# A change to a kernel

A Trainium2 kernel in raw Bass. Each change is traced through the code before it is run; then its result is given, and at the end why.

## The inputs

From the reference program:

~~~python
kernel_name = 'mk_perceiver_d1_seqx_r2_258c3a'
~~~

The reference program's inputs, by name, type and shape:

~~~text
x: float32 [16, 64, 512]
ctx_1024: float32 [16, 1601, 512]
mask_BxSxS2_ik1: int32 [16, 64, 1601]
L0_xattn_gamma: float32 [512]
L0_xattn_beta: float32 [512]
L0_attn_W_qkv: float32 [1536, 512]
L0_attn_W_out: float32 [512, 512]
L0_ffn_router_w: float32 [8, 512]
L0_ffn_expert_w1: float32 [8, 2048, 512]
L0_ffn_expert_w2: float32 [8, 512, 2048]
~~~

## The kernel

This version passes the check below. Parts that the changes do not touch are left out, as marked.

~~~python
from contextlib import ExitStack
import concourse.bass as bass
from concourse import mybir
ALU = mybir.AluOpType
ACT = mybir.ActivationFunctionType
AX = mybir.AxisListType
F32 = mybir.dt.float32
F32R = mybir.dt.float32r
I32 = mybir.dt.int32
P = 128
BATCH, SEQ, D = 16, 64, 512
T = 1601
TILES = BATCH * SEQ // P
KC = D // P
BLK = 512
CHUNKS = -(-T // P)
T_REST = T - (CHUNKS - 1) * P
NBLK = -(-T // BLK)
EXPERTS, FFN = 8, 2048
FB = FFN // BLK
FC = FFN // P
WB, WBLK = 2 * FB, KC * BLK
TOP_K = 2
TOKENS = TILES * P
SLOTS = (TOP_K * TOKENS + EXPERTS * (P - 1)) // P
ROOM = TOKENS // P
PLACES = EXPERTS * ROOM + 1
SCALE = float(D) ** -0.5
EPS = 1e-5
MASKED = -9000000000000000.0
LIMIT = 2.0 ** 53
HUGE = 3.0e38
GUESS = float(0x5F3759DF)
NEWTON = 3
C_ID, C_TRI, C_ONE, C_ME, C_SPARE, C_EXP = 0, P, 2 * P, 3 * P, 3 * P + 1, 3 * P + 2
C_ROOM = C_EXP + EXPERTS
C_SLOT = C_ROOM + EXPERTS
C_END = C_SLOT + SLOTS * EXPERTS
LOADED_TURNED = 1
SUM_ORDER = [NBLK - 1] + list(range(LOADED_TURNED, NBLK - 1)) + list(range(LOADED_TURNED))
TURN_ORDER = [NBLK - 1] + list(range(LOADED_TURNED, NBLK - 1))
FILLS_BLK = {b: 2 * KC if b < NBLK - 1 else 2 for b in TURN_ORDER}
FIRST_FILL = {b: 1 + sum(FILLS_BLK[c] for c in TURN_ORDER[:n]) for n, b in enumerate(TURN_ORDER)}
QK_FILLS = 1 + sum(FILLS_BLK.values())
P_FILLS = -(-CHUNKS // 4)
FILLS = QK_FILLS + P_FILLS
BANKS = 3
def by_act(r):
    return r % 3 != 2
def upto(r, act):
    return sum(by_act(x) == act for x in range(r + 1))
# ... lines 52 to 57 left out
def filled_at(j, r):
    return count_at(j, r, QK_FILLS, FILLS, r + 1)
def copied_at(j, r):
    act = by_act(r)
    return act, count_at(j, r, upto(QK_FILLS - 1, act), upto(FILLS - 1, act), upto(r, act))
# ... lines 63 to 70 left out
class Steps:
    def __init__(self, engine, semaphore):
        self.engine, self.semaphore, self.before, self.n = engine, semaphore, 0, 0
    def then_next(self, instruction):
        instruction.then_inc(self.semaphore, 1)
        self.n += 1
        self.engine.wait_ge(self.semaphore, self.before + self.n)
    def enter(self, turn, per_turn):
        self.start = self.before + self.n
        self.before, self.n, self.per_turn = turn * per_turn + self.start, 0, per_turn
    def leave(self, turns):
        assert self.n == self.per_turn, self.n
        self.before, self.n = self.start + turns * self.per_turn, 0
def build(nc, x, ctx_in, ctx_turned, mask, gamma, beta, w_qkv, w_out, w_router, w1, w2, consts, acc):
    tokens_x = nc.dram_tensor("tokens_x", (TOKENS + P, D), F32, kind="Internal").ap()
    slots_m = nc.dram_tensor("slots_m", (PLACES * P, 2), F32, kind="Internal").ap()
    with ExitStack() as stack:
        def sb(name, shape, dt=F32):
            return stack.enter_context(nc.sbuf_tensor(name, shape, dt))
        def sem(name):
            return stack.enter_context(nc.semaphore(name))
        res = sb("res", [P, TILES * D])
        cst = sb("cst", [P, C_END])
        small = sb("small", [P, 64])
        route = sb("route", [P, 1100])
        zeros = sb("zeros", [P, D])
        nobody = sb("nobody", [P, PLACES, 2])
        with nc.sbuf_tensor("arena", [P, 44358 + 2 * KC * T_REST], F32) as arena:
            pass
        with nc.sbuf_tensor("before_w", [P, 13312], F32), nc.sbuf_tensor("w_raw_space", [P, WB, WBLK], F32) as w_raw_space:
            pass
        low_space = sb("low_space", [P, 12288], F32R)
        rows_space = sb("rows_space", [P, 2 * D])
        w_low = sb("w_low", [P, WB, WBLK], F32R)
        h_parts = sb("h_parts", [P, 2, FC, P], F32R)
        hid = sb("hid", [P, FFN])
        yb_space = sb("yb_space", [P, 2 * D])
        sb("gap", [P, 384])
        mid_space = sb("mid_space", [P, 6144], F32R)
        def view(at, *dims):
            n = 1
            for d in dims:
                n *= d
            a = arena[:, at:at + n]
            if len(dims) == 2:
                a = a.rearrange("p (a b) -> p a b", a=dims[0])
            if len(dims) == 3:
                a = a.rearrange("p (a b c) -> p a b c", a=dims[0], b=dims[1])
            return a
        ident = cst[:, C_ID:C_ID + P]
        before_me = cst[:, C_TRI:C_TRI + P]
# ... lines 122 to 126 left out
        slot_no = cst[:, C_SLOT:C_END].rearrange("p (s e) -> p s e", e=EXPERTS)
        ctxb = [view(i * 2 * CHUNKS * D, 2, CHUNKS, D) for i in range(2)]
        ctxT = [view(26624 + i * 4096, 2, KC, BLK) for i in range(2)]
        ctxT_rest = view(44358, 2, KC, T_REST)
        mask_sb = arena[:, 34816:34816 + T].bitcast(I32)
        bound = arena[:, 36418:36418 + T]
        prob = arena[:, 38020:38020 + T]
        probT = view(39622, CHUNKS, P)
        xqT = [view(41286 + i * D, KC, P) for i in range(2)]
        xq = arena[:, 42310:42310 + D]
        att = arena[:, 42822:42822 + D]
        gam = arena[:, 43334:43334 + D]
        bet = arena[:, 43846:43846 + D]
        wqkv_sb = view(0, 3, KC, D)
        wo_sb = view(6144, KC, D)
        rw_sb = view(12288, KC, EXPERTS)
        SELF = 29696
        xn = [arena[:, SELF + i * D:SELF + (i + 1) * D] for i in range(2)]
        xnT = [view(SELF + (2 + i) * D, KC, P) for i in range(2)]
        qT = [view(SELF + (4 + i) * D, KC, P) for i in range(2)]
        kT = [view(SELF + (6 + i) * D, KC, P) for i in range(2)]
        vv = [arena[:, SELF + (8 + i) * D:SELF + (9 + i) * D] for i in range(2)]
        xr = [arena[:, SELF + (10 + i) * D:SELF + (11 + i) * D] for i in range(2)]
        cT = view(SELF + 12 * D, KC, P)
        xrT = view(SELF + 13 * D, KC, P)
        pr = [arena[:, SELF + 14 * D + i * P:SELF + 14 * D + (i + 1) * P] for i in range(2)]
        prT = arena[:, SELF + 14 * D + 2 * P:SELF + 14 * D + 3 * P]
        xg = [rows_space[:, i * D:(i + 1) * D] for i in range(2)]
        yb = [yb_space[:, i * D:(i + 1) * D] for i in range(2)]
        def flat(tensor, at_):
            return tensor[:, at_:at_ + WBLK]
        w_raw = [w_raw_space[:, b, :] for b in range(WB)]
        w_high = ([flat(low_space, 8192 + b * WBLK) for b in range(2)] + [flat(mid_space, b * WBLK) for b in range(3)]
                  + [flat(low_space, b * WBLK) for b in range(3)])
        xT_parts = [[low_space[:, 6144 + (2 * i + part) * D:6144 + (2 * i + part + 1) * D]
                     .rearrange("p (k t) -> p k t", k=KC) for part in range(2)] for i in range(2)]
        stats, mv, rstd = small[:, 0:6], small[:, 6:8], small[:, 8:9]
        var, half = small[:, 9:10], small[:, 18:19]
# ... lines 165 to 176 left out
        best, low, posf, token = rt(TOP_K), rt(1), rt(1), rt(1)
# ... lines 178 to 189 left out
        ps = stack.enter_context(nc.psum_tensor("ps", [P, 8 * BLK], F32))
        def bank(i, n=1):
            return ps[:, i * BLK:(i + n) * BLK]
        x_in, x1_in, x_rest_in, cst_in, gb_in = sem("x_in"), sem("x1_in"), sem("x_rest_in"), sem("cst_in"), sem("gb_in")
        ctx_here = [[sem(f"ctx_here{i}_{b}") for b in range(NBLK)] for i in range(2)]
# ... lines 195 to 198 left out
        filled = sem("filled")
        copied = {True: sem("copied_by_act"), False: sem("copied_by_dve")}
        scored = sem("scored")
        bound_ready = sem("bound_ready")
        masked = sem("masked")
        negtop_ready = sem("negtop_ready")
        exp_done = sem("exp_done")
        pv_block = sem("pv_block")
        att_read = sem("att_read")
        att_ready = sem("att_ready")
        res1 = sem("res1")
        w_in, zero_set, zero_out = sem("w_in"), sem("zero_set"), sem("zero_out")
        pr_clear = sem("pr_clear")
        xn_ready = sem("xn_ready")
        t1_done, t1_copied = sem("t1_done"), sem("t1_copied")
        q_done, q_copied = sem("q_done"), sem("q_copied")
        k_done, k_copied = sem("k_done"), sem("k_copied")
        v_done, v_copied = sem("v_done"), sem("v_copied")
        s_done, top_ready, e_done, pr_ready = sem("s_done"), sem("top_ready"), sem("e_done"), sem("pr_ready")
        pt_done, pt_copied = sem("pt_done"), sem("pt_copied")
        ct_done, ct_copied = sem("ct_done"), sem("ct_copied")
        o_done, res2 = sem("o_done"), sem("res2")
        xn2_ready = sem("xn2_ready")
        t2_done, t2_copied = sem("t2_done"), sem("t2_copied")
# ... lines 223 to 240 left out
        def in_use(eng):
            return eng.value_load(used[0:1, :], min_val=EXPERTS, max_val=SLOTS)
        def load_block(eng, e, b):
            w, n = (w1, b) if b < FB else (w2, b - FB)
            eng.dma_start(w_raw[b], w[bass.ds(e, 1), :, n * WBLK:(n + 1) * WBLK].rearrange("o p n -> p (o n)")
                          ).then_inc(raw_here[b], 16)
        def tile_of(j):
            return res[:, bass.ds(j * D, D)]
        def carry_waits(dve):
            dve.memset(small[:, 20:21], 0.0)
        def carry_pool_waits(pool, own, column=22):
# ... lines 252 to 278 left out
        def _(sp):
            def load_ctx(p, par, blks=SUM_ORDER):
                for blk in blks:
                    if not (isinstance(p, int) and p < 2):
                        sp.wait_ge(pv_block, p * NBLK + (SUM_ORDER.index(blk) + 1 - 2 * NBLK))
                        if blk == 0:
                            sp.wait_ge(bound_ready, p)
                            load_mask(p)
                    for b in range(2):
                        src = ctx_in[bass.ds(2 * p + b, 1), :, :]
                        if blk < NBLK - 1:
                            sp.dma_start(ctxb[par][:, b, 4 * blk:4 * blk + 4, :],
                                         src[:, blk * BLK:(blk + 1) * BLK, :].rearrange("o (c p) d -> p (o c) d", p=P)
                                         ).then_inc(ctx_here[par][blk], 16)
                        else:
                            sp.dma_start(ctxb[par][0:T_REST, b, CHUNKS - 1, :],
                                         src[:, (CHUNKS - 1) * P:T, :].rearrange("o p d -> p (o d)")
                                         ).then_inc(ctx_here[par][blk], 16)
            def load_turned(p, blk):
                if not (isinstance(p, int) and p == 0):
                    sp.wait_ge(scored, p * NBLK - 1)
                for b in range(2):
                    sp.dma_start(ctxT[blk][:, b, :, :],
                                 ctx_turned[bass.ds(2 * p + b, 1), :, LOADED_TURNED - 1 - blk, :, :]
                                 .rearrange("o p k n -> p (o k) n")).then_inc(ctxT_here[blk], 16)
            def load_mask(p):
                sp.dma_start(mask_sb, mask[bass.ds(p * P, P), :]).then_inc(mask_in, 16)
# ... lines 306 to 323 left out
            load_ctx(1, 1, [0])
            with sp.Fori(1, TILES // 2) as h:
                for par in range(2):
                    p = h * 2 + par
                    load_turned(p, 0)
                    load_ctx(p, par)
            sp.wait_ge(pv_block, NBLK * (TILES - 1))
            sp.dma_start(wqkv_sb, w_qkv.rearrange("p (j k h) -> p j k h", j=3, k=KC)).then_inc(w_in, 16)
            sp.dma_start(wo_sb, w_out.rearrange("p (k h) -> p k h", k=KC)).then_inc(w_in, 16)
            sp.dma_start(rw_sb, w_router.rearrange("p (k e) -> p k e", k=KC)).then_inc(w_in, 16)
            sp.wait_ge(zero_set, 2)
            sp.dma_start(slots_m.rearrange("(s p) d -> p s d", p=P), nobody[:]).then_inc(zero_out, 16)
            sp.dma_start(tokens_x[TOKENS:TOKENS + P, :], zeros[:]).then_inc(zero_out, 16)
            sp.dma_start(acc[TOKENS:TOKENS + P, :], zeros[:]).then_inc(acc_set, 16)
            sp.wait_ge(pv_block, NBLK * TILES)
            for b in range(WB):
                load_block(sp, 0, b)
            with sp.Fori(0, TILES // 2) as h:
                for par in range(2):
                    t = h * 2 + par
# ... lines 344 to 351 left out
        def _(pool):
# ... lines 353 to 394 left out
            def fetch(i, h, par):
# ... lines 396 to 401 left out
                pool.wait_ge(m_here[par], h * 16 + 16)
                carry_pool_waits(pool, rows, 27)
                pool.indirect_dma_start(
                    out=xg[par], out_offset=None, in_=tokens_x,
# ... lines 406 to 408 left out
            def keep(par):
                pool.tensor_copy(gm[par].bitcast(I32), ahead[par].bitcast(I32)).then_inc(gate_ready, 1)
# ... lines 411 to 418 left out
            def slot(i, h, par):
                static = isinstance(i, int)
                if not static or i + 2 < SLOTS:
                    with pool.If(in_use(pool) > i + 1):
                        fetch(i + 2, h + 1, par)
                with pool.If(in_use(pool) > i):
                    add(i, h, par)
                if not static or i + 2 < SLOTS:
                    with pool.If(in_use(pool) > i + 1):
                        keep(par)
# ... lines 429 to 448 left out
        def _(pe):
# ... lines 450 to 508 left out
            def pv(j, h, par):
                pe.wait_ge(exp_done, j + 1)
                for n, blk in enumerate(SUM_ORDER):
                    o = open_fill(j, QK_FILLS + n)
                    for c in range(4 * blk, min(4 * blk + 4, CHUNKS)):
                        m = P if c < CHUNKS - 1 else T_REST
                        mm = pe.transpose(o[0:m, (c % 4) * P:(c % 4 + 1) * P], prob[:, c * P:c * P + m], ident)
                    mm.then_inc(filled, 1)
                if not (isinstance(j, int) and j == 0):
                    pe.wait_ge(att_read, j)
                for n, blk in enumerate(SUM_ORDER):
                    act, count = copied_at(j, QK_FILLS + n)
                    pe.wait_ge(copied[act], count)
                    if blk < LOADED_TURNED:
                        pe.wait_ge(ctx_here[par][blk], h * 32 + 32)
                    chunks = range(4 * blk, min(4 * blk + 4, CHUNKS))
                    for c in chunks:
                        m = P if c < CHUNKS - 1 else T_REST
                        for b in range(2):
                            mm = pe.matmul(att_ps[64 * b:64 * b + 64, :], probT[0:m, c, 64 * b:64 * b + 64],
                                           ctxb[par][0:m, b, c, :], start=(n == 0 and c == chunks[0]),
                                           stop=(n == NBLK - 1 and c == chunks[-1]))
                    mm.then_inc(pv_block, 1)
            pe.wait_ge(cst_in, 16)
            qk(0, 0, 0, -1)
            qk(1, 0, 1, 0)
            pv(0, 0, 0)
            with pe.Fori(0, TILES // 2 - 1) as h:
                for par in range(2):
                    j = h * 2 + (1 + par)
                    qk(j + 1, h + 1, par, j)
                    pv(j, h + par, 1 - par)
            pv(TILES - 1, TILES // 2 - 1, 1)
            S, TB, QB, KB, VB, MB, CB, OB = (bank(n) for n in range(8))
            def turn_first(j, par):
                pe.wait_ge(xn_ready, j + 1)
                for k in range(KC):
                    mm = pe.transpose(TB[:, k * P:(k + 1) * P], xn[par][:, k * P:(k + 1) * P], ident)
                mm.then_inc(t1_done, 1)
            def project(j, par, which, dst, copied_out, done, hcs=range(KC)):
                if 0 in hcs:
                    pe.wait_ge(t1_copied, j + 1)
                    if not isinstance(j, int) or j >= 1:
                        pe.wait_ge(copied_out, j)
                for hc in hcs:
                    for k in range(KC):
                        mm = pe.matmul(dst[:, hc * P:(hc + 1) * P], wqkv_sb[:, which, k, hc * P:(hc + 1) * P],
                                       xnT[par][:, k, :], start=(k == 0), stop=(k == KC - 1))
                if KC - 1 in hcs:
                    mm.then_inc(done, 1)
            def values(j, par):
                if not isinstance(j, int) or j >= 1:
                    pe.wait_ge(v_copied, j)
                for k in range(KC):
                    mm = pe.matmul(VB, xnT[par][:, k, :], wqkv_sb[:, 2, k, :], start=(k == 0), stop=(k == KC - 1))
                mm.then_inc(v_done, 1)
            def own_scores(j, par):
                pe.wait_ge(q_copied, j + 1)
                pe.wait_ge(k_copied, j + 1)
                if not isinstance(j, int) or j >= 1:
                    pe.wait_ge(e_done, j)
                if not isinstance(j, int):
                    pe.wait_ge(picked, j - 1)
                elif j >= 3:
                    pe.wait_ge(pos_ready, j - 2)
                for k in range(KC):
                    mm = pe.matmul(S[:, 0:P], qT[par][:, k, :], kT[par][:, k, :], start=(k == 0), stop=(k == KC - 1))
                mm.then_inc(s_done, 1)
# ... lines 577 to 579 left out
            def weigh(j, par):
                pe.wait_ge(pt_copied, j + 1)
                pe.wait_ge(v_copied, j + 1)
                if not isinstance(j, int) or j >= 1:
                    pe.wait_ge(ct_copied, j)
                for hc in range(KC):
                    mm = pe.matmul(CB[:, hc * P:(hc + 1) * P], vv[par][:, hc * P:(hc + 1) * P], prT,
                                   start=True, stop=True)
                mm.then_inc(ct_done, 1)
            def project_out(j):
                pe.wait_ge(ct_copied, j + 1)
                if not isinstance(j, int) or j >= 1:
                    pe.wait_ge(res2, j)
                for hc in range(KC):
                    mm = pe.matmul(OB, cT[:, hc, :], wo_sb[:, hc, :], start=(hc == 0), stop=(hc == KC - 1))
                mm.then_inc(o_done, 1)
            def turn_second(j, par, first):
                pe.wait_ge(xn2_ready, j + 1)
                pe.wait_ge(t1_copied, first)
                for k in range(KC):
                    mm = pe.transpose(TB[:, k * P:(k + 1) * P], xr[par][:, k * P:(k + 1) * P], ident)
                mm.then_inc(t2_done, 1)
# ... lines 602 to 607 left out
            def ranks(j, par):
                pe.wait_ge(picked, j + 1)
                pe.matmul(S[:, P:P + EXPERTS], before_me, both[par], start=True, stop=False)
                pe.matmul(S[:, P:P + EXPERTS], ones, cum[par], start=False, stop=True).then_inc(rank_done, 1)
            def tile_step(j, par, front, back, back2, late=False):
                if front:
                    turn_first(j + 1, 1 - par)
                own_scores(j, par)
                if front:
                    project(j + 1, 1 - par, 0, QB, q_copied, q_done)
                    project(j + 1, 1 - par, 1, KB, k_copied, k_done, range(2))
                if back:
                    turn_second(j - 1, 1 - par, j + 2 if front else TILES)
                turn_probs(j, par)
                if front:
                    project(j + 1, 1 - par, 1, KB, k_copied, k_done, range(2, KC))
                weigh(j, par)
                if back2:
                    ranks(j - 2, par)
                if back:
                    router(j - 1)
                if late:
                    project_out(j)
                if front:
                    values(j + 1, 1 - par)
                if not late:
                    project_out(j)
            pe.wait_ge(w_in, 48)
            turn_first(0, 0)
            project(0, 0, 0, QB, q_copied, q_done)
            project(0, 0, 1, KB, k_copied, k_done)
            values(0, 0)
            pe.wait_ge(att_read, TILES)
            tile_step(0, 0, True, False, False)
            tile_step(1, 1, True, True, False)
            with pe.Fori(1, TILES // 2 - 1) as h:
                for par in range(2):
                    tile_step(h * 2 + par, par, True, True, True)
            tile_step(TILES - 2, 0, True, True, True, late=True)
            tile_step(TILES - 1, 1, False, True, True)
            pe.wait_ge(pos_ready, TILES - 2)
            ranks(TILES - 2, 0)
# ... lines 650 to 652 left out
            ranks(TILES - 1, 1)
            pe.matmul(bank(6)[:, 0:EXPERTS], ones, cum[TILES % 2], start=True, stop=True).then_inc(count_done, 1)
            UB, HB, YB, XB = [bank(0), bank(1), bank(2)], [bank(3), bank(4)], [bank(5), bank(6)], bank(7)
            def turn_x(i, h, par):
                pe.wait_ge(x_here[par], h * 16 + 16)
                if not isinstance(i, int) or i >= 1:
                    pe.wait_ge(x_ready, i)
                for k in range(KC):
                    mm = pe.transpose(XB[:, k * P:(k + 1) * P], xg[par][:, k * P:(k + 1) * P], ident)
                mm.then_inc(x_turned, 1)
            def product(out, rows, b, k, start, stop):
                high, low = w_high[b][:, k * BLK:(k + 1) * BLK], w_low[:, b, k * BLK:(k + 1) * BLK]
                pe.matmul(out, rows[0], high, start=start, stop=False)
                pe.matmul(out, rows[0], low, start=False, stop=False)
                return pe.matmul(out, rows[1], high, start=False, stop=stop)
            def up(i, e, par, f):
                pe.wait_ge(w_ready, e * WB + (f + 1))
                if not (isinstance(i, int) and i == 0 and f < 3):
                    pe.wait_ge(gelu_done, i * FB + (f - 2))
                for k in range(KC):
                    mm = product(UB[f % 3], [part[:, k, :] for part in xT_parts[par]], f, k, k == 0, k == KC - 1)
                mm.then_inc(up_done, 1)
            def turn_h(i, f):
                pe.wait_ge(gelu_done, i * FB + (f + 1))
                if not (isinstance(i, int) and i == 0 and f < 2):
                    pe.wait_ge(h_ready, i * FB + (f - 1))
                for c in range(4):
                    mm = pe.transpose(HB[f % 2][:, c * P:(c + 1) * P], hid[:, f * BLK + c * P:f * BLK + (c + 1) * P], ident)
                mm.then_inc(h_turned, 1)
            def down(i, e, par, f):
                pe.wait_ge(h_ready, i * FB + (f + 1))
                pe.wait_ge(w_ready, e * WB + (FB + f + 1))
                for c in range(4):
                    mm = product(YB[par], [h_parts[:, part, 4 * f + c, :] for part in range(2)], FB + f, c,
                                 f == 0 and c == 0, f == FB - 1 and c == 3)
                mm.then_inc(down_done, 1)
            def slot(i, h, par, last=False):
                e = 0 if isinstance(i, int) and i == 0 else pe.value_load(
                    slot_e[0:1, bass.ds(i, 1)], min_val=0, max_val=EXPERTS - 1)
                pe.wait_ge(x_ready, i + 1)
                up(i, e, par, 0)
                up(i, e, par, 1)
                turn_h(i, 0)
                up(i, e, par, 2)
                turn_h(i, 1)
                up(i, e, par, 3)
                turn_h(i, 2)
                if not isinstance(i, int) or i >= 2:
                    pe.wait_ge(y_ready, i - 1)
                down(i, e, par, 0)
                down(i, e, par, 1)
                turn_h(i, 3)
                if not last:
                    turn_x(i + 1, h + par, 1 - par)
                down(i, e, par, 2)
                down(i, e, par, 3)
# ... lines 709 to 719 left out
        def _(act):
# ... lines 721 to 739 left out
            p_copies(0)
            with act.Fori(0, TILES // 2 - 1) as h:
                for par in range(2):
                    j = h * 2 + (1 + par)
# ... lines 744 to 747 left out
            p_copies(TILES - 1)
            def copy_t1(j, par):
                act.wait_ge(t1_done, j + 1)
                if not isinstance(j, int) or j >= 2:
                    act.wait_ge(v_done, j - 1)
                act.copy(xnT[par], bank(1).rearrange("p (k t) -> p k t", k=KC)).then_inc(t1_copied, 1)
            def copy_qkv(j, par):
                for n, (done, copied_out, dst) in enumerate(((q_done, q_copied, qT), (k_done, k_copied, kT),
                                                             (v_done, v_copied, vv))):
                    act.wait_ge(done, j + 1)
                    if not isinstance(j, int) or j >= 2:
                        act.wait_ge(s_done if n < 2 else ct_done, j - 1)
                    src = bank(2 + n)
                    if n < 2:
                        src = src.rearrange("p (k t) -> p k t", k=KC)
                    act.copy(dst[par], src).then_inc(copied_out, 1)
            def own_exps(j, par):
                act.wait_ge(top_ready, j + 1)
                for b in range(2):
                    q = slice(64 * b, 64 * b + 64)
                    e = nc.scalar.activation(pr[par][q, 64 * b:64 * b + 64], bank(0)[q, 64 * b:64 * b + 64], ACT.Exp,
                                             bias=negtop[q, par:par + 1], scale=SCALE,
                                             accum_out=rowsum[q, par:par + 1])
                e.then_inc(e_done, 1)
            def gate_exp(j, par):
                act.wait_ge(picked, j + 1)
                nc.scalar.activation(ratio[par], ratio[par], ACT.Exp).then_inc(ratio_ready, 1)
            copy_t1(0, 0)
            copy_qkv(0, 0)
            act.wait_ge(pr_clear, 2)
            copy_t1(1, 1)
            own_exps(0, 0)
            copy_qkv(1, 1)
            copy_t1(2, 0)
            own_exps(1, 1)
            copy_qkv(2, 0)
            with act.Fori(1, TILES // 2 - 1) as h:
                for par in range(2):
                    j = h * 2 + par
# ... lines 787 to 797 left out
            def split_high(e, b):
                act.wait_ge(raw_here[b], e * 16 + 16)
                act.copy(w_high[b], w_raw[b]).then_inc(w_high_ready, 1)
            def expert(i):
                return act.value_load(slot_e[0:1, bass.ds(i, 1)], min_val=0, max_val=EXPERTS - 1)
            def gelu(i, f):
                act.wait_ge(up_done, i * FB + (f + 1))
                if not (isinstance(i, int) and i == 0):
                    act.wait_ge(h_turned, i * FB + (f - FB + 1))
                nc.scalar.activation(hid[:, f * BLK:(f + 1) * BLK], bank(f % 3), ACT.Gelu).then_inc(gelu_done, 1)
            def high_h(i, f):
                act.wait_ge(h_turned, i * FB + (f + 1))
                if not (isinstance(i, int) and i == 0):
                    act.wait_ge(down_done, i * FB + (f - FB + 1))
                act.copy(h_parts[:, 0, 4 * f:4 * f + 4, :], bank(3 + f % 2).rearrange("p (c t) -> p c t", c=4)
                         ).then_inc(h_high_ready, 1)
            def high_x(i, par):
                act.wait_ge(x_turned, i + 1)
                act.copy(xT_parts[par][0], bank(7).rearrange("p (k t) -> p k t", k=KC)).then_inc(x_high_ready, 1)
            def slot(i, par, last=False):
                static = isinstance(i, int)
                e = 0 if static and i == 0 else expert(i)
                first = None if static and i == 0 else (e > expert(i - 1))
                after = None if last else expert(i + 1)
                def if_first(b):
                    if first is None:
                        split_high(e, b)
                    else:
                        with act.If(first):
                            split_high(e, b)
                gelu(i, 0)
                if_first(5)
                gelu(i, 1)
                if not last:
                    with act.If(after > e):
                        load_block(act, after, 0)
                        load_block(act, after, 1)
                high_h(i, 0)
                if_first(6)
                gelu(i, 2)
                high_h(i, 1)
                if_first(7)
                if not last:
                    with act.If(after > e):
                        load_block(act, after, 2)
                        split_high(after, 0)
                gelu(i, 3)
                high_h(i, 2)
                if not last:
                    with act.If(after > e):
                        load_block(act, after, 3)
                        split_high(after, 1)
                        act.wait_ge(down_done, i * FB + 1)
                        load_block(act, after, 4)
                high_h(i, 3)
                if not last:
                    high_x(i + 1, 1 - par)
                    with act.If(after > e):
                        for b in range(5, WB):
                            act.wait_ge(down_done, i * FB + (b - FB + 1))
                            load_block(act, after, b)
                            split_high(after, b - 3)
            for b in range(2):
                split_high(0, b)
            gate_exp(TILES - 2, 0)
            gate_exp(TILES - 1, 1)
            act.wait_ge(res1, TILES)
            for b in range(2, 5):
                split_high(0, b)
            nc.scalar.activation(small[:, 26:27], half, ACT.Gelu)
            act.wait_ge(o_done, TILES)
            high_x(0, 0)
            act.wait_ge(slot_ready, 1)
            slot(0, 0)
            slot(1, 1)
            with act.Fori(1, SLOTS // 2) as h:
                for par in range(2):
                    with act.If(in_use(act) > h * 2 + par):
# ... lines 876 to 879 left out
        def _(dve):
# ... lines 881 to 884 left out
            def rsqrt_step(v):
# ... lines 886 to 888 left out
                own.then_next(dve.tensor_tensor(rstd, rstd, half, ALU.mult))
            def moments(src):
                carry_waits(dve)
                own.then_next(dve.bn_stats(stats, src))
                carry_waits(dve)
                own.then_next(dve.bn_aggr(mv, stats))
            NORM = 2 + 2 + 3 * NEWTON
            def normalize(dst, src):
                moments(src)
                rsqrt_start(var, mv[:, 1:2])
                for _ in range(NEWTON):
                    rsqrt_step(var)
                return dve.tensor_scalar(dst, src, mv[:, 0:1], rstd, ALU.subtract, ALU.mult)
            def queries(p):
                if not isinstance(p, int) or p >= 1:
                    dve.wait_ge(filled, filled_at(p - 2 if not isinstance(p, int) or p > 1 else -1, 0))
                normalize(xq, tile_of(p)).then_inc(xq_ready, 1)
            def softmax(j, par):
# ... lines 907 to 916 left out
            def attended(j, par):
                dve.wait_ge(pv_block, j * NBLK + NBLK)
                own.then_next(dve.reciprocal(inv, rowsum[:, par:par + 1]))
                if not isinstance(j, int) or j >= 1:
                    dve.wait_ge(res1, j)
                dve.tensor_scalar(att, bank(7), inv, None, ALU.mult).then_inc(att_read, 1)
                dve.wait_ge(att_read, j + 1)
            def attended_norm(part):
                if part == 0:
                    moments(att)
                if part == 1:
                    rsqrt_start(var, mv[:, 1:2])
                if 2 <= part < 2 + NEWTON:
                    rsqrt_step(var)
                if part == 2 + NEWTON:
                    dve.tensor_scalar(att, att, mv[:, 0:1], rstd, ALU.subtract, ALU.mult).then_inc(att_ready, 1)
            def copies(j, p, par, rs):
                for r in rs:
                    if not by_act(r):
                        dve.wait_ge(filled, filled_at(j, r))
                        place(dve, j, p, par, r).then_inc(copied[False], 1)
            dve.wait_ge(x_in, 16)
            queries(0)
# ... lines 940 to 970 left out
            def first_norm(j, par):
                dve.wait_ge(res1, j + 1)
                if not isinstance(j, int) or j >= 2:
                    dve.wait_ge(t1_done, j - 1)
                normalize(xn[par], tile_of(j)).then_inc(xn_ready, 1)
            def tops(j, par):
                dve.wait_ge(s_done, j + 1)
                for b in range(2):
                    q = slice(64 * b, 64 * b + 64)
                    own.then_next(dve.tensor_reduce(top[q, :], bank(0)[q, 64 * b:64 * b + 64], AX.X, ALU.max))
                dve.tensor_scalar(negtop[:, par:par + 1], top, -SCALE, None, ALU.mult).then_inc(top_ready, 1)
            def probs(j, par):
                dve.wait_ge(e_done, j + 1)
                own.then_next(dve.reciprocal(inv, rowsum[:, par:par + 1]))
                dve.tensor_scalar(pr[par], pr[par], inv, None, ALU.mult).then_inc(pr_ready, 1)
            def copy_pt(j):
                dve.wait_ge(pt_done, j + 1)
                if not isinstance(j, int) or j >= 1:
                    dve.wait_ge(ct_done, j)
                dve.tensor_copy(prT, bank(5)[:, 0:P]).then_inc(pt_copied, 1)
            def copy_ct(j):
                dve.wait_ge(ct_done, j + 1)
                if not isinstance(j, int) or j >= 1:
                    dve.wait_ge(o_done, j)
                dve.tensor_copy(cT, bank(6).rearrange("p (k t) -> p k t", k=KC)).then_inc(ct_copied, 1)
            def copy_t2(j):
                dve.wait_ge(t2_done, j + 1)
                if not isinstance(j, int) or j >= 1:
                    dve.wait_ge(r_done, j)
                dve.tensor_copy(xrT, bank(1).rearrange("p (k t) -> p k t", k=KC)).then_inc(t2_copied, 1)
            def route_first(j, par):
                dve.wait_ge(r_done, j + 1)
                own.then_next(dve.tensor_copy(logit, bank(5)[:, P:P + EXPERTS]))
                src = logit
                for n in range(TOP_K):
                    own.then_next(dve.tensor_reduce(best[:, n:n + 1], src, AX.X, ALU.max))
                    own.then_next(dve.tensor_scalar(tmp, src, best[:, n:n + 1], -100.0, ALU.is_equal, ALU.mult))
                    own.then_next(dve.tensor_tensor(tmp, tmp, expert_no, ALU.add))
                    own.then_next(dve.tensor_reduce(low, tmp, AX.X, ALU.min))
                    own.then_next(dve.tensor_scalar(pick[par][n], tmp, low, None, ALU.is_equal))
                    if n == 0:
                        own.then_next(dve.scalar_tensor_tensor(out=logit2, in0=pick[par][0], scalar=-HUGE, in1=logit,
# ... lines 1013 to 1017 left out
            FIRST_STEPS = 1 + 5 * TOP_K + 1 + 2
            def route_second(j, par):
                dve.wait_ge(places_free, j + 1)
                dve.wait_ge(rank_done, j + 1)
                own.then_next(dve.tensor_tensor(rank, bank(0)[:, P:P + EXPERTS], room_at, ALU.add))
                for n in range(TOP_K):
                    own.then_next(dve.tensor_tensor(tmp, pick[par][n], rank, ALU.mult))
                    own.then_next(dve.tensor_reduce(posf, tmp, AX.X, ALU.add))
                    own.then_next(dve.tensor_copy(pos[par][:, n:n + 1], posf))
                    own.then_next(dve.tensor_copy(meta_i[par][:, n, 1:2], token))
                dve.wait_ge(ratio_ready, j + 1)
                own.then_next(dve.tensor_scalar(low, ratio[par], 1.0, None, ALU.add))
                own.then_next(dve.reciprocal(meta[par][:, 0, 0:1], low))
                own.then_next(dve.tensor_tensor(meta[par][:, 1, 0:1], ratio[par], meta[par][:, 0, 0:1], ALU.mult))
                dve.tensor_scalar(token, token, float(P), None, ALU.add).then_inc(pos_ready, 1)
                dve.wait_ge(pos_ready, j + 1)
            SECOND_STEPS = 1 + 4 * TOP_K + 3
            def second_norm(j, h, par):
                dve.wait_ge(o_done, j + 1)
                dve.tensor_tensor(tile_of(j), bank(7), tile_of(j), ALU.add).then_inc(res2, 1)
                dve.wait_ge(res2, j + 1)
                if not isinstance(j, int) or j >= 2:
                    dve.wait_ge(x_out[par], h * 16)
                normalize(xr[par], tile_of(j)).then_inc(xn2_ready, 1)
            def tile_step(j, h, par, front, back, back2, late=False):
                tops(j, par)
                probs(j, par)
                if back:
                    copy_t2(j - 1)
                copy_pt(j)
                if front:
                    first_norm(j + 2, par)
                copy_ct(j)
                if back2:
                    route_second(j - 2, par)
                if late:
                    second_norm(j, h, par)
                if back:
                    route_first(j - 1, 1 - par)
                if not late:
                    second_norm(j, h, par)
            own.then_next(dve.memset(cum[0], 0.0))
            own.then_next(dve.tensor_copy(token, me))
            first_norm(0, 0)
            first_norm(1, 1)
            attended(TILES - 1, 1)
            for part in range(3 + NEWTON):
                attended_norm(part)
            tile_step(0, 0, 0, True, False, False)
            tile_step(1, 0, 1, True, True, False)
            with dve.Fori(1, TILES // 2 - 1) as h:
                own.enter(h - 1, 2 * (2 + 1 + 2 * NORM + FIRST_STEPS + SECOND_STEPS))
                for par in range(2):
                    tile_step(h * 2 + par, h, par, True, True, True)
                own.leave(TILES // 2 - 2)
            for j in range(TILES - 2, TILES):
                tile_step(j, j // 2, j % 2, False, True, True, late=(j == TILES - 2))
            copy_t2(TILES - 1)
            route_second(TILES - 2, 0)
            route_first(TILES - 1, 1)
            def split_low(e, b):
                dve.wait_ge(w_high_ready, e * WB + (b + 1))
                dve.tensor_tensor(w_low[:, b, :], w_raw[b], w_high[b].bitcast(F32), ALU.subtract).then_inc(w_ready, 1)
            def low_x(i, par):
                dve.wait_ge(x_high_ready, i + 1)
                dve.tensor_tensor(xT_parts[par][1], bank(7).rearrange("p (k t) -> p k t", k=KC),
                                  xT_parts[par][0].bitcast(F32), ALU.subtract).then_inc(x_ready, 1)
            route_second(TILES - 1, 1)
            split_low(0, 0)
# ... lines 1087 to 1107 left out
            def low_h(i, f):
                dve.wait_ge(h_high_ready, i * FB + (f + 1))
                chunks = slice(4 * f, 4 * f + 4)
                dve.tensor_tensor(h_parts[:, 1, chunks, :], bank(3 + f % 2).rearrange("p (c t) -> p c t", c=4),
                                  h_parts[:, 0, chunks, :].bitcast(F32), ALU.subtract).then_inc(h_ready, 1)
            def copy_y(i, h, par):
                dve.wait_ge(down_done, i * FB + FB)
                if not isinstance(i, int) or i >= 2:
                    dve.wait_ge(added[par], h * 16)
                dve.wait_ge(gate_ready, i + 1)
                dve.tensor_scalar(yb[par], bank(5 + par), gm[par][:, 0:1], None, ALU.mult).then_inc(y_ready, 1)
            def expert(i):
                return dve.value_load(slot_e[0:1, bass.ds(i, 1)], min_val=0, max_val=EXPERTS - 1)
            def slot(i, h, par, last=False):
                static = isinstance(i, int)
                e = 0 if static and i == 0 else expert(i)
                first = None if static and i == 0 else (e > expert(i - 1))
                after = None if last else expert(i + 1)
                def if_first(b):
                    if first is None:
                        split_low(e, b)
                    else:
                        with dve.If(first):
                            split_low(e, b)
                def if_after(*blocks):
                    if not last:
                        with dve.If(after > e):
                            for b in blocks:
                                split_low(after, b)
                if_first(5)
                low_h(i, 0)
                if_first(6)
                low_h(i, 1)
                if_first(7)
                if_after(0)
                low_h(i, 2)
                if_after(1)
                low_h(i, 3)
                if not last:
                    low_x(i + 1, 1 - par)
                if_after(2, 3, 4)
                copy_y(i, h, par)
# ... lines 1150 to 1160 left out
def kernel(x, ctx_1024, mask_BxSxS2_ik1, L0_xattn_gamma, L0_xattn_beta, L0_attn_W_qkv, L0_attn_W_out,
# ... lines 1162 to 1192 left out
    args = [nc.dram_tensor(k, v.shape, mybir.dt.from_np(v.dtype), kind="ExternalInput").ap() for k, v in a.items()]
    out = nc.dram_tensor("out_0", (TOKENS + P, D), F32, kind="ExternalOutput").ap()
# ... lines 1195 to 1198 left out
~~~

## The check

Each version is built for the chip and then run in the instruction-level simulator with its race detector on. The run must end, and the outputs must be finite and agree with the reference within bounds. A version can fail by a data race, a semaphore race, a deadlock, NaN or inf, wrong values, a read of memory that it has not written, or a refusal by the build. The simulator fills memory that was never written with NaN and refuses most reads of bytes that still belong to an earlier tile. The race detector takes semaphore waits and drains, with what follows from them, as order. Queue order serves between TensorE's matmuls and transposes, except in the row-tile case below; on another engine it does not order a compute instruction's write after an earlier compute instruction's read, whatever the distance. It also counts as data races, when nothing orders them, two engines on one PSUM bank and 32-partition quadrant, reads included; two matmuls from different row tiles of one tiling mode into one bank and quadrant; and two Pool instructions in which different Q7 cores both read or both write the same 16 partitions, the cores being counted from each operand's start partition. A wait on an engine's compute instruction covers its earlier compute instructions. Most reads of SBUF or PSUM bytes last written under another tensor's name are refused, padding included.

## Change 1, to the kernel above

~~~diff
--- before.py
+++ after.py
@@ -97,6 +97,17 @@
         nobody = sb("nobody", [P, PLACES, 2])
         with nc.sbuf_tensor("arena", [P, 44358 + 2 * KC * T_REST], F32) as arena:
             pass
+        with ExitStack() as given_back:
+            def lay(name, shape, dt):
+                return given_back.enter_context(nc.sbuf_tensor(name, shape, dt))
+            lay("before_vo", [P, 4096], F32)
+            with nc.sbuf_tensor("vo_raw", [P, 2, WBLK], F32) as vo_raw:
+                pass
+            vo_low = lay("vo_low", [P, 2, WBLK], F32R)
+            vo_high = lay("vo_high", [P, 2, WBLK], F32R)
+            lay("before_parts", [P, 37248 - 12288], F32)
+            xn_parts = lay("xn_parts", [P, 2, 2, KC, P], F32R)
+            c_parts = lay("c_parts", [P, 2, KC, P], F32R)
         with nc.sbuf_tensor("before_w", [P, 13312], F32), nc.sbuf_tensor("w_raw_space", [P, WB, WBLK], F32) as w_raw_space:
             pass
         low_space = sb("low_space", [P, 12288], F32R)
@@ -137,8 +148,7 @@
         att = arena[:, 42822:42822 + D]
         gam = arena[:, 43334:43334 + D]
         bet = arena[:, 43846:43846 + D]
-        wqkv_sb = view(0, 3, KC, D)
-        wo_sb = view(6144, KC, D)
+        wqk_sb = view(0, 2, KC, D)
         rw_sb = view(12288, KC, EXPERTS)
         SELF = 29696
         xn = [arena[:, SELF + i * D:SELF + (i + 1) * D] for i in range(2)]
@@ -147,7 +157,6 @@
         kT = [view(SELF + (6 + i) * D, KC, P) for i in range(2)]
         vv = [arena[:, SELF + (8 + i) * D:SELF + (9 + i) * D] for i in range(2)]
         xr = [arena[:, SELF + (10 + i) * D:SELF + (11 + i) * D] for i in range(2)]
-        cT = view(SELF + 12 * D, KC, P)
         xrT = view(SELF + 13 * D, KC, P)
         pr = [arena[:, SELF + 14 * D + i * P:SELF + 14 * D + (i + 1) * P] for i in range(2)]
         prT = arena[:, SELF + 14 * D + 2 * P:SELF + 14 * D + 3 * P]
@@ -207,6 +216,9 @@
         att_read = sem("att_read")
         att_ready = sem("att_ready")
         res1 = sem("res1")
+        vo_in = [sem(f"vo_in{i}") for i in range(2)]
+        vo_high_ready, vo_ready = sem("vo_high_ready"), sem("vo_ready")
+        xn_high_ready, xn_parts_ready = sem("xn_high_ready"), sem("xn_parts_ready")
         w_in, zero_set, zero_out = sem("w_in"), sem("zero_set"), sem("zero_out")
         pr_clear = sem("pr_clear")
         xn_ready = sem("xn_ready")
@@ -328,8 +340,9 @@
                     load_turned(p, 0)
                     load_ctx(p, par)
             sp.wait_ge(pv_block, NBLK * (TILES - 1))
-            sp.dma_start(wqkv_sb, w_qkv.rearrange("p (j k h) -> p j k h", j=3, k=KC)).then_inc(w_in, 16)
-            sp.dma_start(wo_sb, w_out.rearrange("p (k h) -> p k h", k=KC)).then_inc(w_in, 16)
+            sp.dma_start(wqk_sb, w_qkv[:, 0:2 * WBLK].rearrange("p (j k h) -> p j k h", j=2, k=KC)).then_inc(w_in, 16)
+            sp.dma_start(vo_raw[:, 0, :], w_qkv[:, 2 * WBLK:]).then_inc(vo_in[0], 16)
+            sp.dma_start(vo_raw[:, 1, :], w_out).then_inc(vo_in[1], 16)
             sp.dma_start(rw_sb, w_router.rearrange("p (k e) -> p k e", k=KC)).then_inc(w_in, 16)
             sp.wait_ge(zero_set, 2)
             sp.dma_start(slots_m.rearrange("(s p) d -> p s d", p=P), nobody[:]).then_inc(zero_out, 16)
@@ -540,6 +553,11 @@
                     pv(j, h + par, 1 - par)
             pv(TILES - 1, TILES // 2 - 1, 1)
             S, TB, QB, KB, VB, MB, CB, OB = (bank(n) for n in range(8))
+            def product(out, rows, high, low, k, start, stop):
+                high, low = high[:, k * BLK:(k + 1) * BLK], low[:, k * BLK:(k + 1) * BLK]
+                pe.matmul(out, rows[0], high, start=start, stop=False)
+                pe.matmul(out, rows[0], low, start=False, stop=False)
+                return pe.matmul(out, rows[1], high, start=False, stop=stop)
             def turn_first(j, par):
                 pe.wait_ge(xn_ready, j + 1)
                 for k in range(KC):
@@ -552,15 +570,19 @@
                         pe.wait_ge(copied_out, j)
                 for hc in hcs:
                     for k in range(KC):
-                        mm = pe.matmul(dst[:, hc * P:(hc + 1) * P], wqkv_sb[:, which, k, hc * P:(hc + 1) * P],
+                        mm = pe.matmul(dst[:, hc * P:(hc + 1) * P], wqk_sb[:, which, k, hc * P:(hc + 1) * P],
                                        xnT[par][:, k, :], start=(k == 0), stop=(k == KC - 1))
                 if KC - 1 in hcs:
                     mm.then_inc(done, 1)
             def values(j, par):
                 if not isinstance(j, int) or j >= 1:
                     pe.wait_ge(v_copied, j)
+                if isinstance(j, int) and j == 0:
+                    pe.wait_ge(vo_ready, 1)
+                pe.wait_ge(xn_parts_ready, j + 1)
                 for k in range(KC):
-                    mm = pe.matmul(VB, xnT[par][:, k, :], wqkv_sb[:, 2, k, :], start=(k == 0), stop=(k == KC - 1))
+                    mm = product(VB, [xn_parts[:, par, part, k, :] for part in range(2)], vo_high[:, 0, :],
+                                 vo_low[:, 0, :], k, k == 0, k == KC - 1)
                 mm.then_inc(v_done, 1)
             def own_scores(j, par):
                 pe.wait_ge(q_copied, j + 1)
@@ -590,8 +612,11 @@
                 pe.wait_ge(ct_copied, j + 1)
                 if not isinstance(j, int) or j >= 1:
                     pe.wait_ge(res2, j)
+                else:
+                    pe.wait_ge(vo_ready, 2)
                 for hc in range(KC):
-                    mm = pe.matmul(OB, cT[:, hc, :], wo_sb[:, hc, :], start=(hc == 0), stop=(hc == KC - 1))
+                    mm = product(OB, [c_parts[:, part, hc, :] for part in range(2)], vo_high[:, 1, :], vo_low[:, 1, :],
+                                 hc, hc == 0, hc == KC - 1)
                 mm.then_inc(o_done, 1)
             def turn_second(j, par, first):
                 pe.wait_ge(xn2_ready, j + 1)
@@ -660,17 +685,13 @@
                 for k in range(KC):
                     mm = pe.transpose(XB[:, k * P:(k + 1) * P], xg[par][:, k * P:(k + 1) * P], ident)
                 mm.then_inc(x_turned, 1)
-            def product(out, rows, b, k, start, stop):
-                high, low = w_high[b][:, k * BLK:(k + 1) * BLK], w_low[:, b, k * BLK:(k + 1) * BLK]
-                pe.matmul(out, rows[0], high, start=start, stop=False)
-                pe.matmul(out, rows[0], low, start=False, stop=False)
-                return pe.matmul(out, rows[1], high, start=False, stop=stop)
             def up(i, e, par, f):
                 pe.wait_ge(w_ready, e * WB + (f + 1))
                 if not (isinstance(i, int) and i == 0 and f < 3):
                     pe.wait_ge(gelu_done, i * FB + (f - 2))
                 for k in range(KC):
-                    mm = product(UB[f % 3], [part[:, k, :] for part in xT_parts[par]], f, k, k == 0, k == KC - 1)
+                    mm = product(UB[f % 3], [part[:, k, :] for part in xT_parts[par]], w_high[f],
+                                 w_low[:, f, :], k, k == 0, k == KC - 1)
                 mm.then_inc(up_done, 1)
             def turn_h(i, f):
                 pe.wait_ge(gelu_done, i * FB + (f + 1))
@@ -683,7 +704,8 @@
                 pe.wait_ge(h_ready, i * FB + (f + 1))
                 pe.wait_ge(w_ready, e * WB + (FB + f + 1))
                 for c in range(4):
-                    mm = product(YB[par], [h_parts[:, part, 4 * f + c, :] for part in range(2)], FB + f, c,
+                    mm = product(YB[par], [h_parts[:, part, 4 * f + c, :] for part in range(2)], w_high[FB + f],
+                                 w_low[:, FB + f, :], c,
                                  f == 0 and c == 0, f == FB - 1 and c == 3)
                 mm.then_inc(down_done, 1)
             def slot(i, h, par, last=False):
@@ -751,6 +773,8 @@
                 if not isinstance(j, int) or j >= 2:
                     act.wait_ge(v_done, j - 1)
                 act.copy(xnT[par], bank(1).rearrange("p (k t) -> p k t", k=KC)).then_inc(t1_copied, 1)
+                act.wait_ge(t1_copied, j + 1)
+                act.copy(xn_parts[:, par, 0, :, :], xnT[par]).then_inc(xn_high_ready, 1)
             def copy_qkv(j, par):
                 for n, (done, copied_out, dst) in enumerate(((q_done, q_copied, qT), (k_done, k_copied, kT),
                                                              (v_done, v_copied, vv))):
@@ -773,6 +797,9 @@
                 act.wait_ge(picked, j + 1)
                 nc.scalar.activation(ratio[par], ratio[par], ACT.Exp).then_inc(ratio_ready, 1)
             copy_t1(0, 0)
+            for n in range(2):
+                act.wait_ge(vo_in[n], 16)
+                act.copy(vo_high[:, n, :], vo_raw[:, n, :]).then_inc(vo_high_ready, 1)
             copy_qkv(0, 0)
             act.wait_ge(pr_clear, 2)
             copy_t1(1, 1)
@@ -857,6 +884,7 @@
                             act.wait_ge(down_done, i * FB + (b - FB + 1))
                             load_block(act, after, b)
                             split_high(after, b - 3)
+            act.wait_ge(o_done, TILES)
             for b in range(2):
                 split_high(0, b)
             gate_exp(TILES - 2, 0)
@@ -865,7 +893,6 @@
             for b in range(2, 5):
                 split_high(0, b)
             nc.scalar.activation(small[:, 26:27], half, ACT.Gelu)
-            act.wait_ge(o_done, TILES)
             high_x(0, 0)
             act.wait_ge(slot_ready, 1)
             slot(0, 0)
@@ -992,7 +1019,10 @@
                 dve.wait_ge(ct_done, j + 1)
                 if not isinstance(j, int) or j >= 1:
                     dve.wait_ge(o_done, j)
-                dve.tensor_copy(cT, bank(6).rearrange("p (k t) -> p k t", k=KC)).then_inc(ct_copied, 1)
+                src = bank(6).rearrange("p (k t) -> p k t", k=KC)
+                own.then_next(dve.tensor_copy(c_parts[:, 0, :, :], src))
+                dve.tensor_tensor(c_parts[:, 1, :, :], src, c_parts[:, 0, :, :].bitcast(F32), ALU.subtract
+                                  ).then_inc(ct_copied, 1)
             def copy_t2(j):
                 dve.wait_ge(t2_done, j + 1)
                 if not isinstance(j, int) or j >= 1:
@@ -1039,6 +1069,14 @@
                 if not isinstance(j, int) or j >= 2:
                     dve.wait_ge(x_out[par], h * 16)
                 normalize(xr[par], tile_of(j)).then_inc(xn2_ready, 1)
+            def low_xn(j, par):
+                dve.wait_ge(xn_high_ready, j + 1)
+                dve.tensor_tensor(xn_parts[:, par, 1, :, :], xnT[par], xn_parts[:, par, 0, :, :].bitcast(F32),
+                                  ALU.subtract).then_inc(xn_parts_ready, 1)
+            def low_vo(n):
+                dve.wait_ge(vo_high_ready, n + 1)
+                dve.tensor_tensor(vo_low[:, n, :], vo_raw[:, n, :], vo_high[:, n, :].bitcast(F32), ALU.subtract
+                                  ).then_inc(vo_ready, 1)
             def tile_step(j, h, par, front, back, back2, late=False):
                 tops(j, par)
                 probs(j, par)
@@ -1048,6 +1086,8 @@
                 if front:
                     first_norm(j + 2, par)
                 copy_ct(j)
+                if not isinstance(j, int) or j + 1 < TILES:
+                    low_xn(j + 1, 1 - par)
                 if back2:
                     route_second(j - 2, par)
                 if late:
@@ -1060,13 +1100,16 @@
             own.then_next(dve.tensor_copy(token, me))
             first_norm(0, 0)
             first_norm(1, 1)
+            low_xn(0, 0)
+            low_vo(0)
             attended(TILES - 1, 1)
             for part in range(3 + NEWTON):
                 attended_norm(part)
+            low_vo(1)
             tile_step(0, 0, 0, True, False, False)
             tile_step(1, 0, 1, True, True, False)
             with dve.Fori(1, TILES // 2 - 1) as h:
-                own.enter(h - 1, 2 * (2 + 1 + 2 * NORM + FIRST_STEPS + SECOND_STEPS))
+                own.enter(h - 1, 2 * (2 + 1 + 1 + 2 * NORM + FIRST_STEPS + SECOND_STEPS))
                 for par in range(2):
                     tile_step(h * 2 + par, h, par, True, True, True)
                 own.leave(TILES // 2 - 2)
~~~

### Trace

1. The hunks, in order.
- Allocation: after the arena closes, `vo_raw`, `vo_low`, `vo_high`, `xn_parts` and `c_parts` are laid over its bytes and given back.
- Views: `wqkv_sb` becomes `wqk_sb` (two matrices); `wo_sb` and `cT` go.
- Semaphores: `vo_in[2]`, `vo_high_ready`, `vo_ready`, `xn_high_ready`, `xn_parts_ready`.
- SP: the weight loads are split; two of them now signal `vo_in`.
- PE: a general `product`; `values`, `project_out`, `up` and `down` are adapted to it, and `project` reads `wqk_sb`.
- ACT: a rounding copy in `copy_t1`, copies to `vo_high`, and the `o_done` wait moved ahead of `split_high(0, 0)`.
- DVE: `copy_ct` in two parts, `low_xn`, `low_vo`, their calls, and one more step in `own.enter`.

2. Layout, in floats from the arena's base. `T_REST` = 1601 - 1536 = 65, so the arena is 44358 + 520 = 44878. `before_vo` is 0..4096 and `vo_raw` is 4096..8192. `vo_raw` is given back, so `vo_low` takes the same 4096..8192. `vo_high` is 8192..12288, `before_parts` runs to 37248, `xn_parts` is 37248..39296 and `c_parts` is 39296..40320. All of it lies inside the arena's range, so no space is added.

3. Is `vo_raw` under `vo_low` safe? `low_vo` reads `vo_raw[:, n, :]` and writes `vo_low[:, n, :]` at the same addresses in the same order. After that only `vo_low` is read there. Block 1 still holds `vo_raw` bytes when block 0 is written, and the two are disjoint. ACT's read of `vo_raw` precedes through `dve.wait_ge(vo_high_ready, n + 1)`. Names and order agree.

4. Do the loads land on live context? `ctxb[0]` is 0..13312, since 2 * 13 * 512 = 13312. Tile 7 uses `ctxb[1]`. `sp.wait_ge(pv_block, NBLK * (TILES - 1))` waits for 4 * 7 = 28 blocks, which covers tile 6, the last reader of `ctxb[0]`. The loads to 0..4096, 4096..8192 and 12288..12320 are free to start. ACT's writes to 8192..12288 follow `vo_in`, hence the same wait.

5. The counts of the split loads. Before, three DMAs signalled `w_in`: `wqkv_sb`, `wo_sb` and `rw_sb`, 16 each, so 48. After:
`sp.dma_start(wqk_sb, ...).then_inc(w_in, 16)`
`sp.dma_start(vo_raw[:, 0, :], ...).then_inc(vo_in[0], 16)`
`sp.dma_start(vo_raw[:, 1, :], w_out).then_inc(vo_in[1], 16)`
`sp.dma_start(rw_sb, ...).then_inc(w_in, 16)`
Now `w_in` receives 16 + 16 = 32.

6. Who waits on `w_in`? The printed PE code has `pe.wait_ge(w_in, 48)` just before `turn_first(0, 0)`. Does the diff change that line? The hunk in `project_out` starts at old line 590 and new line 612, an offset of 22, and has three more lines after than before. The next hunk starts at old 660 and new 685, an offset of 25. Nothing between them is altered, and the wait lies between them. It still asks for 48.

7. Could another increment supply the missing 16? Some SP lines are left out and are not guessed at. In the printed code the passing total of three loads is exactly the 48 waited for, and no other printed line signals `w_in`. A hidden fourth signal would have let the old wait pass with one weight still in flight, so it is not plausible. The Trainium skill's DMA page says a completion adds 16 in all and that only the full count means the data has landed, so two loads cannot make 48.

8. What follows on the other engines? PE finishes `pv(7)` and stops with `w_in` at 32. ACT passes `p_copies(TILES - 1)` and in `copy_t1(0, 0)` waits for `t1_done` 1, which only `turn_first(0, 0)` gives. DVE runs `first_norm(0, 0)` and `first_norm(1, 1)`, then `low_xn(0, 0)` waits for `xn_high_ready` 1, which ACT has not reached. None of the three can move PE's count, and SP has no later printed `w_in` load.

9. Does a race come earlier? Before the stop, the only new accesses that run are the `vo_raw` DMAs, ordered in step 4. The `xn_parts`, `vo_high`, `vo_low` and `c_parts` writes all sit behind waits that the stopped PE holds up.

10. The remaining places, briefly, as if the wait were met. `xn_parts` overlays `bound` (36418..38019) and `prob` (38020..39621). ACT's first write follows `t1_done` 1, which PE signals after `pv(7)`, so the PE reads are over, and `exp_done` put the softmax before those. For reuse, `copy_t1(j)` waits for `v_done` at j - 1. That covers `values(j - 2)`, and through its `xn_parts_ready` wait also `low_xn(j - 2)`, a reader of `xnT[par]`. At j = 2 that is `v_done` 1.

11. `copy_ct`: both reads of bank 6 follow `ct_done` j + 1, and `weigh(j + 1)` waits for `ct_copied`, signalled by the second instruction. Its first part goes through `own.then_next`, which adds one step per tile. `own.enter` went from 2 + 1 to 2 + 1 + 1, which agrees. `c_parts` is rewritten only after `o_done` j.

12. Would the new DVE order form a cycle by itself? `values(j + 1)` needs `xn_parts_ready` j + 2, given by `low_xn(j + 1)` after `copy_ct(j)`. That needs `ct_done` j + 1 from `weigh(j)`, which PE issues before `values(j + 1)`. For j = 6, `j + 1 < TILES` still gives `low_xn(7)`, and for j = 7 it is skipped. `project_out(0)` needs `vo_ready` 2, from `low_vo(1)` ahead of `tile_step(0)`. `low_xn(0, 0)` ahead of `attended(7)` is harmless, since PE waits for `att_read` 8 only after `values(0)`. No second cycle appears.

13. The feed-forward overlays: `w_high[0]` and `w_high[1]` are `low_space` 8192..12288, the bytes of `vo_high`, and `w_high[2..4]` are `mid_space` from 37248, over `xn_parts` and `c_parts`. `act.wait_ge(o_done, TILES)` now precedes all five, so the last `project_out`, and `values` before it, have read them.

14. Weighing: one fault stands, and it is certain on every schedule. `w_in` reaches 32 on the printed lines while PE waits for 48, so PE should never enter the second phase, with ACT and DVE held behind it. No race or refusal is seen earlier. The forecast is a hang.

Verdict before the run: it deadlocks (chance of passing: 3 in 100).

### Result

The version deadlocked.

~~~text
DeadlockException: Deadlock detected!
simulate(): machine quiescent with 20 timeline(s) still parked — deadlock:
  core 0 I-1840: parked on SemWait { wait: SyncWait { sync_type: semaphore, id: 137, ant_name: Some("w_in"), wait_mode: sem_ge_imm, wait_value: Some(48), wait_reg: None }, receive_overhead_ns: 12 }
  core 0 I-3630: parked on SemWait { wait: SyncWait { sync_type: semaphore, id: 142, ant_name: Some("t1_done"), wait_mode: sem_ge_imm, wait_value: Some(1), wait_reg: None }, receive_overhead_ns: 8 }
  core 0 I-380: parked on SemWait { wait: SyncWait { sync_type: semaphore, id: 129, ant_name: Some("att_ready"), wait_mode: sem_ge_imm, wait_value: Some(8), wait_reg: None }, receive_overhead_ns: 35 }
[cut]
~~~

## Trying a fix

Steps 5 to 8 found this fault. The message's `w_in` wait for 48 is PE's, while two loads give 32; `t1_done` 1 is ACT's wait in `copy_t1(0, 0)`. `att_ready` 8 likely starves because DVE stops in `low_xn(0, 0)` before `attended(TILES - 1, 1)`. The rest is cut.

~~~diff
--- before.py
+++ after.py
@@ -658,5 +658,5 @@
                 if not late:
                     project_out(j)
-            pe.wait_ge(w_in, 48)
+            pe.wait_ge(w_in, 32)
             turn_first(0, 0)
             project(0, 0, 0, QB, q_copied, q_done)
~~~

The two remaining `w_in` loads give exactly 32, so PE can enter `turn_first(0, 0)` with both complete. The value and output weights have their own waits through `vo_in`, `vo_high_ready` and `vo_ready`. The second phase now runs for the first time, so its overlays, the extra `own` step and the moved `o_done` wait are tested. Those orders hold on the printed lines; left-out ACT steps and rounding carry the remaining risk. Chance of passing: 88 in 100.

The patched version passed the check.

The run confirms that 32 is the reachable count and that the second phase then ends with outputs within bounds; the patched version was not run on a chip. The patch cures the fault: the wait still covers both loads left on `w_in`. It gives up no overlap and no part of the change, and the printed code shows no other place to mend. The DVE stop, called likely, was not shown by any run.

## Why change 1 failed

Rule, from the code: a `wait_ge` passes only when the increments that exist can reach its value. Before the change, all three weight loads signalled `w_in`, so the one wait before `turn_first(0, 0)` both could be met and covered the query, key, value, output and router weights. The expert weights have waits of their own on `w_ready`.

A chip would hang as well (not run): the DMA page of the Trainium skill gives a full completion increment of 16 per transfer, and no printed line adds more.

The trace in hindsight. The forecast of a hang was right. Steps 5 to 7 decided it, with the hunk offsets 22 and 25 showing that the wait was untouched. Step 7 set a possible hidden signal aside by inference over left-out SP lines; the parked wait and the pass of the patched version settle it. Step 8's account of ACT agrees with the message, which gives the wait for `t1_done` 1 but names no engine; its account of DVE remains likely, that instruction not being in the printed part. The pass also bears out steps 10 to 13 for the simulator: no second cycle and no overlay race was reported.

To carry over. When a load shared by one semaphore is split and some parts signal new semaphores, recount the increments left on the old one against every wait on it, including waits that the diff does not touch.
